# A change to a kernel

A Trainium2 kernel in Tile. Each change is traced through the code before it is run; then its result is given, and at the end why.

## The reference

~~~python
import numpy as np
import jax
import jax.numpy as jnp
def _softmax(x, axis=-1):
    return jax.nn.softmax(x, axis=axis)
def _gelu(x):
    return jax.nn.gelu(x, approximate=True)
def _silu(x):
    return jax.nn.silu(x)
def _sigmoid(x):
    return jax.nn.sigmoid(x)
def _layernorm(x, axis=-1, eps=1e-5):
    m = jnp.mean(x, axis=axis, keepdims=True)
    v = jnp.var(x, axis=axis, keepdims=True)
    return (x - m) / jnp.sqrt(v + eps)
def _scatter_add(tgt, idx, src, axis=0):
    return tgt.at[idx].add(src)
def _segment_sum(src, seg, n):
    return jax.ops.segment_sum(src, seg, n)
kernel_name = 'mk_adj_preln_d2_adj_512_cae5a0'
def setup_inputs(seed: int = 0):
    np.random.seed(seed)
    _w = jnp.asarray
    def _rec_inputs():
        import jax
        import jax.numpy as jnp
        _gk = jax.random.key(seed)
        x = -0.0002928 + 1 * jax.random.normal(jax.random.fold_in(_gk, 1), (4096, 512), jnp.float32)
        _w = (1.0 + jnp.arange(4096, dtype=jnp.float32)) ** -0.5
        _w = _w / _w.mean()
        _pij = jnp.clip(0.000976562 * _w[:, None] * _w[None, :], 0.0, 1.0)
        _a = jax.random.uniform(jax.random.fold_in(_gk, 2), (4096, 4096)) < _pij
        _af = _a.astype(jnp.float32)
        adj = _af
        return x, adj
    x, adj = _rec_inputs()
    def _L0_gnn_setup():
        import jax, jax.numpy as jnp
        import numpy as np
        N = 8192
        D_IN = 512
        D_OUT = 512
        NEG_BIG = -9000000000000000.0
        key = jax.random.key(seed)
        kx, ka, kw, kb, kn, ke = jax.random.split(key, 6)
        x = jax.random.normal(kx, (N, D_IN), dtype=jnp.float32)
        adj = (jax.random.uniform(ka, (N, N)) > 0.9).astype(jnp.float32)
        stdv = 1.0 / np.sqrt(D_OUT)
        weight = jax.random.uniform(kw, (D_IN, D_OUT), minval=-stdv, maxval=stdv, dtype=jnp.float32)
        bias = jax.random.uniform(kb, (D_OUT,), minval=-stdv, maxval=stdv, dtype=jnp.float32)
        node_w = jax.random.uniform(kn, (D_IN, 1), minval=-1.0, maxval=1.0, dtype=jnp.float32)
        stdv_e = 1.0 / np.sqrt(D_IN)
        edge_w = jax.random.uniform(ke, (D_IN, D_IN), minval=-stdv_e, maxval=stdv_e, dtype=jnp.float32)
        return {'x': x, 'adj': adj, 'weight': weight, 'bias': bias, 'node_w': node_w, 'edge_w': edge_w}
    _L0_gnn_all = _L0_gnn_setup()
    _L0_gnn_in = {k: v for k, v in _L0_gnn_all.items() if k in ('weight', 'bias', 'node_w', 'edge_w', )}
    del _L0_gnn_all
    def _L1_gnn_setup():
        import jax, jax.numpy as jnp
        import numpy as np
        N, IN_DIM, H, D = (4096, 512, 8, 64)
        NEG = -1000000000.0
        key = jax.random.key(seed)
        k1, k2, k3, k4, k5, k6 = jax.random.split(key, 6)
        data = jax.random.normal(k1, (N, IN_DIM), dtype=jnp.float32)
        r = jax.random.uniform(k2, (N, N), dtype=jnp.float32)
        connectivity = jnp.where(r < 0.05, 0.0, NEG).astype(jnp.float32)
        lim_w = float(np.sqrt(6.0 / (IN_DIM + H * D)))
        W = jax.random.uniform(k3, (H * D, IN_DIM), jnp.float32, -lim_w, lim_w)
        b = jnp.zeros((H * D,), jnp.float32)
        lim_p = float(np.sqrt(6.0 / (H * D + 1)))
        src_proj = jax.random.uniform(k4, (1, H, D), jnp.float32, -lim_p, lim_p)
        trg_proj = jax.random.uniform(k5, (1, H, D), jnp.float32, -lim_p, lim_p)
        return {'data': data, 'connectivity': connectivity, 'W': W, 'b': b, 'src_proj': src_proj, 'trg_proj': trg_proj}
    _L1_gnn_all = _L1_gnn_setup()
    _L1_gnn_in = {k: v for k, v in _L1_gnn_all.items() if k in ('W', 'b', 'src_proj', 'trg_proj', )}
    del _L1_gnn_all
    return {
        "x": x,
        "adj": adj,
        "L0_gnn_weight": _L0_gnn_in["weight"],
        "L0_gnn_bias": _L0_gnn_in["bias"],
        "L0_gnn_node_w": _L0_gnn_in["node_w"],
        "L0_gnn_edge_w": _L0_gnn_in["edge_w"],
        "L1_gnn_W": _L1_gnn_in["W"],
        "L1_gnn_b": _L1_gnn_in["b"],
        "L1_gnn_src_proj": _L1_gnn_in["src_proj"],
        "L1_gnn_trg_proj": _L1_gnn_in["trg_proj"],
    }
def reference(x, adj, L0_gnn_weight, L0_gnn_bias, L0_gnn_node_w, L0_gnn_edge_w, L1_gnn_W, L1_gnn_b, L1_gnn_src_proj, L1_gnn_trg_proj):
    import jax
    import jax.numpy as jnp
    def _L0_gnn_ref(x, adj, weight, bias, node_w, edge_w):
        import jax, jax.numpy as jnp
        import numpy as np
        N = 8192
        D_IN = 512
        D_OUT = 512
        NEG_BIG = -9000000000000000.0
        node_att = jax.nn.softmax(x @ node_w, axis=0)
        h = x @ edge_w
        e = h @ h.T
        e = jnp.where(adj > 0, e, NEG_BIG)
        edge_att = jax.nn.softmax(e, axis=1)
        combined_att = node_att * edge_att
        support = x @ weight
        output = adj * combined_att @ support
        return output + bias
    def _L1_gnn_ref(data, connectivity, W, b, src_proj, trg_proj):
        import jax, jax.numpy as jnp
        import numpy as np
        N, IN_DIM, H, D = (4096, 512, 8, 64)
        NEG = -1000000000.0
        data1 = (data @ W.T + b).reshape(N, H, D)
        src = jnp.einsum('nhd,xhd->nh', data1, src_proj)
        trg = jnp.einsum('nhd,xhd->nh', data1, trg_proj)
        e = src.T[:, :, None] + trg.T[:, None, :]
        e = jnp.where(e >= 0, e, 0.01 * e)
        e = e + connectivity[None, :, :]
        scores = jax.nn.softmax(e, axis=-1)
        out = jnp.einsum('hnm,hmd->hnd', scores, data1.transpose(1, 0, 2))
        out = out.transpose(1, 0, 2).reshape(N, H * D)
        return out
    h = jnp.maximum(_layernorm(x, axis=-1), 0.0)
    x = x + _L0_gnn_ref(h, adj, L0_gnn_weight, L0_gnn_bias, L0_gnn_node_w, L0_gnn_edge_w)
    h = jnp.maximum(_layernorm(x, axis=-1), 0.0)
    x = x + _L1_gnn_ref(h, adj, L1_gnn_W, L1_gnn_b, L1_gnn_src_proj, L1_gnn_trg_proj)
    return x
~~~

## The kernel

This version passes the check below.

~~~python
from contextlib import ExitStack
import concourse.bass as bass
import concourse.tile as tile
from concourse import bass_isa, mybir
from concourse._compat import with_exitstack
from concourse.masks import make_identity
FP = mybir.dt.float32
AF = mybir.ActivationFunctionType
ALU = mybir.AluOpType
AX = mybir.AxisListType
PSUM = bass.MemoryType.PSUM
DRAM = bass.MemoryType.DRAM
P = 128
NEG_BIG = -9000000000000000.0
LOWEST = -3.0e38
EPS = 1e-5
SLOPE = 0.01
def row_bcast(ap, n, offset=0):
    return bass.AP(tensor=ap.tensor, offset=ap.offset + offset, ap=[[0, P], [1, n]])
@with_exitstack
def kernel_body(
    ctx: ExitStack,
    tc: tile.TileContext,
    x: bass.AP,
    adj: bass.AP,
    adj_t: bass.AP,
    weight: bass.AP,
    bias: bass.AP,
    node_w: bass.AP,
    edge_w: bass.AP,
    w1t: bass.AP,
    b1: bass.AP,
    src_proj: bass.AP,
    trg_proj: bass.AP,
    out: bass.AP,
):
    nc = tc.nc
    N, F = x.shape
    H, D = 8, 64
    HG, WL = 4, 1024
    WT = WL // P
    NT = N // P
    KC = F // P
    BL = 512
    NB = N // BL
    TB = BL // P
    const = ctx.enter_context(tc.tile_pool(name="const", bufs=1))
    dram = ctx.enter_context(tc.tile_pool(name="dram", bufs=1, space=DRAM))
    ident = const.tile([P, P], FP, name="ident")
    make_identity(nc, ident)
    eps = const.tile([P, 1], FP, name="eps")
    nc.vector.memset(eps, EPS)
    x1 = dram.tile([N, F], FP, name="x1")
    z_d = dram.tile([H * NT, P], FP, name="z_d")
    e_d = dram.tile([N, N], FP, name="e_d")
    mx_d = [dram.tile([TB, P], FP, name=f"mx_d{b}") for b in range(NB)]
    xb_d = dram.tile([N, F], FP, name="xb_d")
    big = ctx.enter_context(tc.tile_pool(name="l0", bufs=1))
    sup = big.tile([P, NT, F], FP, name="sup")
    na = big.tile([P, NT], FP, name="na")
    s_n = big.tile([P, H, NT], FP, name="s_n")
    t_m = big.tile([P, H, NT], FP, name="t_m")
    ones = big.tile([P, 1], FP, name="ones")
    nc.vector.memset(ones, 1.0)
    l0 = ExitStack()
    mid = l0.enter_context(tc.tile_pool(name="mid", bufs=1))
    rm = mid.tile([P, NT, NB], FP, name="rm")
    acc_z = mid.tile([P, BL], FP, name="acc_z")
    mb_0 = mid.tile([P, BL], FP, name="mb_0")
    first = ExitStack()
    hep = first.enter_context(tc.tile_pool(name="het", bufs=1))
    he_t = [hep.tile([P, KC, BL], FP, name=f"he_t{b}") for b in range(NB)]
    with tc.tile_pool(name="w0", bufs=1) as wp, tc.tile_pool(name="a0", bufs=2) as ap_, tc.tile_pool(
        name="a0s", bufs=8
    ) as sp, tc.tile_pool(name="a0p", bufs=2, space=PSUM) as pp, tc.manual_schedule():
        we = wp.tile([P, KC, F], FP, name="we")
        ws = wp.tile([P, KC, F], FP, name="ws")
        nw_b = wp.tile([P, F], FP, name="nw_b")
        nw = wp.tile([P, KC], FP, name="nw")
        bias_b = wp.tile([P, F], FP, name="bias_b")
        nc.sync.dma_start(nw, node_w)
        nc.scalar.dma_start(ws, weight.rearrange("(k p) f -> p k f", p=P))
        nc.scalar.dma_start(we, edge_w.rearrange("(k p) f -> p k f", p=P))
        nc.scalar.dma_start(bias_b, row_bcast(bias, F))
        pw = pp.tile([P, KC, P], FP, name="pt")
        for k in range(KC):
            nc.tensor.matmul(pw[:, k, :], nw[:, k:k + 1].to_broadcast([P, P]), ident, start=True, stop=True)
        nc.vector.tensor_copy(nw_b.rearrange("p (k q) -> p k q", k=KC), pw)
        lg = wp.tile([P, NT], FP, name="lg")
        xts, mvs, sds, hs, hts = {}, {}, {}, {}, {}
        def fetch(t):
            xts[t] = sp.tile([P, F], FP, name="xt")
            nc.sync.dma_start(xts[t], x[t * P:(t + 1) * P, :])
        def stats(t):
            st = sp.tile([P, 6], FP, name="st")
            nc.vector.bn_stats(st, xts[t])
            mvs[t] = sp.tile([P, 2], FP, name="mv")
            nc.vector.bn_aggr(mvs[t], st)
            sds[t] = sp.tile([P, 1], FP, name="sd")
            nc.scalar.activation(sds[t], mvs[t][:, 1:2], AF.Sqrt, bias=eps)
        def norm(t):
            rs = sp.tile([P, 1], FP, name="rs")
            nc.vector.reciprocal(rs, sds.pop(t))
            mr = sp.tile([P, 1], FP, name="mr")
            nc.vector.scalar_tensor_tensor(mr, mvs.pop(t)[:, 0:1], -1.0, rs, op0=ALU.mult, op1=ALU.mult)
            hs[t] = sp.tile([P, F], FP, name="h", bufs=5)
            nc.scalar.activation(hs[t], xts[t], AF.Relu, bias=mr, scale=rs)
        def turn(t):
            b, j = divmod(t, TB)
            if j == 0:
                hts[b] = ap_.tile([P, KC, BL], FP, name="h_t")
            h = hs.pop(t)
            pt = pp.tile([P, KC, P], FP, name="pt")
            for k in range(KC):
                nc.tensor.transpose(pt[:, k, :], h[:, k * P:(k + 1) * P], ident)
            hw = sp.tile([P, F], FP, name="hw", bufs=2)
            nc.vector.tensor_tensor_reduce(hw, h, nw_b, 1.0, 0.0, ALU.mult, ALU.add, lg[:, t:t + 1])
            nc.vector.tensor_copy(hts[b][:, :, j * P:(j + 1) * P], pt)
            xb = sp.tile([P, F], FP, name="xb", bufs=1)
            nc.gpsimd.tensor_tensor(xb, xts.pop(t), bias_b, ALU.add)
            nc.gpsimd.dma_start(xb_d[t * P:(t + 1) * P, :], xb)
        def support(t):
            b, j = divmod(t, TB)
            ps = pp.tile([P, F], FP, name="ps")
            for k in range(KC):
                nc.tensor.matmul(ps, hts[b][:, k, j * P:(j + 1) * P], ws[:, k, :],
                                 start=(k == 0), stop=(k == KC - 1))
            nc.vector.tensor_copy(sup[:, t, :], ps)
        def edges(b, d):
            pe = pp.tile([P, BL], FP, name="pe")
            for k in range(KC):
                nc.tensor.matmul(pe, we[:, k, d * P:(d + 1) * P], hts[b][:, k, :],
                                 start=(k == 0), stop=(k == KC - 1))
            nc.scalar.copy(he_t[b][:, d, :], pe)
        done = {fetch: 0, stats: 0, norm: 0}
        def upto(f, t):
            while done[f] < min(t + 1, NT):
                f(done[f])
                done[f] += 1
        def step(t):
            if t < NT:
                ahead = 0 if t < TB else 3
                for u in range(t, t + ahead + 1):
                    upto(fetch, u + 4)
                    upto(stats, u)
                    upto(norm, u)
                    upto(stats, u + 1)
                turn(t)
        for t in range(TB):
            step(t)
            if t > 0:
                support(t - 1)
        support(TB - 1)
        for b in range(NB):
            for j in range(TB):
                edges(b, j)
                step((b + 1) * TB + j)
            if b + 1 < NB:
                for j in range(TB):
                    support((b + 1) * TB + j)
        m1 = sp.tile([P, 1], FP, name="m1")
        nc.vector.tensor_reduce(m1, lg, AX.X, ALU.max)
        m2 = sp.tile([P, 1], FP, name="m2")
        nc.gpsimd.partition_all_reduce(m2, m1, P, bass_isa.ReduceOp.max)
        m3 = sp.tile([P, 1], FP, name="m3")
        nc.vector.tensor_scalar(m3, m2, -1.0, None, ALU.mult)
        s1 = sp.tile([P, 1], FP, name="s1")
        nc.scalar.activation(na, lg, AF.Exp, bias=m3, accum_out=s1)
        s2 = sp.tile([P, 1], FP, name="s2")
        nc.gpsimd.partition_all_reduce(s2, s1, P, bass_isa.ReduceOp.add)
        s3 = sp.tile([P, 1], FP, name="s3")
        nc.vector.reciprocal(s3, s2)
        nc.vector.tensor_scalar(na, na, s3, None, ALU.mult)
    def maxima(i, acc, psum, pool):
        mx = pool.tile([P, TB], FP, name="mx")
        nc.vector.tensor_reduce(mx, rm[:, i * TB:(i + 1) * TB, i:NB], AX.X, ALU.max)
        pc = psum.tile([P, TB, P], FP, name="pt")
        for j in range(TB):
            nc.tensor.transpose(pc[:, j, :], acc[:, j * P:(j + 1) * P], ident)
        cm = pool.tile([P, TB], FP, name="cm")
        nc.vector.tensor_reduce(cm, pc, AX.X, ALU.max)
        nc.vector.tensor_tensor(mx, mx, cm, ALU.max)
        yield
        pm = psum.tile([P, BL], FP, name="pt")
        nc.tensor.transpose(pm[:TB, 0:P], mx, ident)
        ms = pool.tile([TB, P], FP, name="ms")
        nc.vector.tensor_copy(ms, pm[:TB, 0:P])
        nc.gpsimd.dma_start(mx_d[i], ms)
    with tc.tile_pool(name="mx", bufs=1) as mxp, tc.tile_pool(name="b_a", bufs=6) as adjp, tc.tile_pool(
        name="b_e", bufs=4
    ) as esp, tc.tile_pool(name="b_m", bufs=2) as mkp, tc.tile_pool(name="b_s", bufs=2) as sp, tc.tile_pool(
        name="b_p", bufs=6, space=PSUM
    ) as p_e, tc.tile_pool(name="b_x", bufs=2, space=PSUM) as p_x, tc.manual_schedule():
        accs = [mxp.tile([P, BL], FP, name=f"acc{b}") for b in range(NB - 1)] + [acc_z]
        items = [(i, j, t) for i in range(NB) for j in range(i, NB) for t in range(i * TB, (i + 1) * TB)]
        loaded, masks = {}, {}
        def parts(i, j, t):
            w = (j + 1) * BL - t * P if j == i else BL
            return w, (j + 1) * BL - w, P if j == i else 0
        def load(i, j, t):
            w, lo, sk = parts(i, j, t)
            rows = slice(t * P, (t + 1) * P)
            ar = adjp.tile([P, BL], FP, name="ar")
            nc.sync.dma_start(ar[:, :w], adj[rows, lo:lo + w])
            ac = None
            if w > sk:
                ac = adjp.tile([P, BL], FP, name="ac")
                nc.sync.dma_start(ac[:, sk:w], adj_t[rows, lo + sk:lo + w])
            loaded[i, j, t] = ar, ac
        def mask(i, j, t):
            w, lo, sk = parts(i, j, t)
            ar, ac = loaded.pop((i, j, t))
            mk = mkp.tile([P, BL], FP, name="mk")
            nc.vector.tensor_scalar(mk[:, :w], ar[:, :w], 0.0, NEG_BIG, ALU.is_le, ALU.mult)
            mc = None
            if ac is not None:
                mc = mkp.tile([P, BL], FP, name="mc")
                nc.vector.tensor_scalar(mc[:, sk:w], ac[:, sk:w], 0.0, NEG_BIG, ALU.is_le, ALU.mult)
            masks[i, j, t] = mk, mc
        def scores(i, j, t):
            w, lo, sk = parts(i, j, t)
            mk, mc = masks.pop((i, j, t))
            pe = p_e.tile([P, BL], FP, name="pe")
            for k in range(KC):
                nc.tensor.matmul(pe[:, :w], he_t[i][:, k, (t % TB) * P:(t % TB + 1) * P], he_t[j][:, k, BL - w:],
                                 start=(k == 0), stop=(k == KC - 1))
            es = esp.tile([P, BL], FP, name="es")
            nc.scalar.copy(es[:, :w], pe[:, :w])
            nc.gpsimd.dma_start(e_d[t * P:(t + 1) * P, lo:lo + w], es[:, :w])
            nc.vector.tensor_tensor_reduce(mk[:, :w], pe[:, :w], mk[:, :w], 1.0, NEG_BIG, ALU.add, ALU.max,
                                           rm[:, t, j:j + 1])
            if mc is not None:
                acc = accs[j][:, BL - w + sk:]
                if t == 0:
                    nc.vector.tensor_tensor(acc, pe[:, sk:w], mc[:, sk:w], ALU.add)
                else:
                    nc.vector.tensor_tensor(mc[:, sk:w], pe[:, sk:w], mc[:, sk:w], ALU.add)
                    nc.vector.tensor_tensor(acc, acc, mc[:, sk:w], ALU.max)
        nc.vector.memset(accs[0][:, 0:P], LOWEST)
        ends = {}
        for n in range(-6, len(items)):
            for f, ahead in ((load, 6), (mask, 1), (scores, 0)):
                if 0 <= n + ahead < len(items):
                    f(*items[n + ahead])
            if n >= 0:
                i, j, t = items[n]
                if j == NB - 1 and t % TB == TB - 1 and i < NB - 1:
                    ends[n + 2] = ends[n + 3] = maxima(i, accs[i], p_x, sp)
                next(ends.get(n, iter(())), None)
                if (i, j) == (1, 1) and t % TB == TB - 1:
                    nc.sync.dma_start(mb_0, row_bcast(mx_d[0], BL))
    first.close()
    with tc.tile_pool(name="c_a", bufs=11) as adjp, tc.tile_pool(name="c_b", bufs=4) as ebp, tc.tile_pool(
        name="c_e", bufs=9
    ) as etp, tc.tile_pool(name="c_w", bufs=3) as wkp, tc.tile_pool(name="c_t", bufs=3) as atp, tc.tile_pool(
        name="c_m", bufs=2
    ) as mxp, tc.tile_pool(name="c_o", bufs=4) as iop, tc.tile_pool(name="c_s", bufs=2) as sp, tc.tile_pool(
        name="c_p", bufs=1, space=PSUM
    ) as p_o, tc.tile_pool(name="c_q", bufs=3, space=PSUM) as p_t, tc.tile_pool(
        name="c_r", bufs=1, space=PSUM
    ) as p_r, tc.manual_schedule():
        steps = [(b, m) for b in range(NB) for m in range(NT)]
        blk = {}
        src, aj, ex, at = {}, {}, {}, {}
        def rows_of(m):
            return slice(m * P, (m + 1) * P)
        def load(b, m):
            cols = slice(b * BL, (b + 1) * BL)
            if m == 0:
                mb = mxp.tile([P, BL], FP, name="mb") if b else mb_0
                if b:
                    nc.gpsimd.dma_start(mb, row_bcast(mx_d[b], BL))
                blk[b] = [mb, None, None, None]
            if m // TB == b:
                if m % TB == 0:
                    eb = ebp.tile([P, TB, BL], FP, name="eb")
                    for i in range(TB):
                        q = (m + i) * P
                        nc.sync.dma_start(eb[:, i, i * P:], e_d[q:q + P, q:(b + 1) * BL])
                        src[b, m + i] = eb
            elif m // TB < b:
                et = etp.tile([P, BL], FP, name="et")
                nc.sync.dma_start(et, e_d[rows_of(m), cols])
                src[b, m] = et
            elif m % TB == 0:
                eb = ebp.tile([P, TB, BL], FP, name="eb")
                nc.sync.dma_start(eb, e_d[cols, m * P:m * P + BL].rearrange("(j p) f -> p j f", p=P))
                for i in range(TB):
                    src[b, m + i] = eb
            a = adjp.tile([P, BL], FP, name="a")
            nc.sync.dma_start(a, adj_t[rows_of(m), cols])
            aj[b, m] = a
        def turn(b, m):
            i = m % TB
            n = TB if m // TB > b else i if m // TB == b else 0
            eb = src[b, m]
            parts = []
            if n > 0:
                pt = p_t.tile([P, BL], FP, name="pt")
                for j in range(n):
                    nc.tensor.transpose(pt[:, j * P:(j + 1) * P], eb[:, j, i * P:(i + 1) * P], ident)
                parts.append((slice(0, n * P), pt))
            if n < TB:
                parts.append((slice(n * P, BL), eb[:, i, :] if m // TB == b else eb))
            src[b, m] = parts
        def exps(b, m):
            mk = wkp.tile([P, BL], FP, name="mk")
            nc.vector.tensor_scalar(mk, aj[b, m], 0.0, NEG_BIG, ALU.is_le, ALU.mult)
            d = wkp.tile([P, BL], FP, name="d")
            for cs, part in src.pop((b, m)):
                nc.vector.tensor_tensor(d[:, cs], part[:, cs], blk[b][0][:, cs], ALU.subtract)
            nc.vector.tensor_tensor(d, d, mk, ALU.add)
            e = wkp.tile([P, BL], FP, name="ex")
            nc.scalar.activation(e, d, AF.Exp)
            ex[b, m] = e
        def weigh(b, m):
            e = ex[b, m]
            w = atp.tile([P, BL], FP, name="at")
            nc.vector.tensor_tensor(w, e, aj.pop((b, m)), ALU.mult)
            at[b, m] = w
            if m == 0:
                return
            if m == 1:
                racc = mxp.tile([P, BL], FP, name="racc")
                blk[b][1] = racc
                nc.gpsimd.tensor_tensor(racc, ex.pop((b, 0)), e, ALU.add)
            else:
                racc = blk[b][1]
                nc.gpsimd.tensor_tensor(racc, racc, e, ALU.add)
            del ex[b, m]
        def gather(b, m):
            if m == 0:
                blk[b][2] = [p_o.tile([P, F], FP, name=f"po{j}") for j in range(TB)]
                blk[b][3] = []
            if m == TB * 2:
                for j in range(TB):
                    xt = iop.tile([P, F], FP, name="xt")
                    nc.sync.dma_start(xt, xb_d[rows_of(b * TB + j), :])
                    blk[b][3].append(xt)
            mb, racc, po, xts = blk[b]
            last = m == NT - 1
            if last:
                rs = p_r.tile([P, TB], FP, name="rs")
                for j in range(TB):
                    nc.tensor.matmul(rs[:, j:j + 1], racc[:, j * P:(j + 1) * P], ones, start=True, stop=True)
            w = at.pop((b, m))
            for j in range(TB):
                nc.tensor.matmul(po[j], w[:, j * P:(j + 1) * P], sup[:, m, :], start=(m == 0), stop=last)
            if last:
                for j in range(TB):
                    oc = iop.tile([P, F], FP, name="oc")
                    if b < NB - 1:
                        nc.scalar.copy(oc, po[j])
                    left.append((b * TB + j, oc if b < NB - 1 else po[j], oc, rs if j == 0 else None, xts[j]))
        left, scale = [], {}
        def finish():
            t, acc, oc, rs, xt = left.pop(0)
            b, j = divmod(t, TB)
            if j == 0:
                sc = sp.tile([P, TB], FP, name="sc")
                nc.vector.reciprocal(sc, rs)
                nc.vector.tensor_tensor(sc, sc, na[:, b * TB:(b + 1) * TB], ALU.mult)
                scale[b] = sc
            nc.vector.scalar_tensor_tensor(oc, acc, scale[b][:, j:j + 1], xt, op0=ALU.mult, op1=ALU.add)
            nc.gpsimd.dma_start(x1[rows_of(t), :], oc)
        wt = {}
        xl, mvs, sds, hs, hts, vps = {}, {}, {}, {}, {}, {}
        def heads(ap):
            return ap.rearrange("p (h d) -> p h d", h=H)
        def w_fetch():
            wt["w1"] = ebp.tile([P, TB, BL], FP, name="eb")
            nc.scalar.dma_start(wt["w1"], w1t.rearrange("(k p) f -> p k f", p=P))
            for key, ap in (("b", b1), ("s", src_proj), ("t", trg_proj)):
                wt[key] = adjp.tile([P, BL], FP, name="a")
                nc.scalar.dma_start(wt[key], row_bcast(ap, F))
        def fetch(t):
            xl[t] = etp.tile([P, BL], FP, name="et")
            nc.sync.dma_start(xl[t], x1[rows_of(t), :])
        def stats(t):
            st = sp.tile([P, 6], FP, name="st", bufs=4)
            nc.vector.bn_stats(st, xl[t])
            mvs[t] = sp.tile([P, 2], FP, name="mv", bufs=6)
            nc.vector.bn_aggr(mvs[t], st)
            sds[t] = sp.tile([P, 1], FP, name="sd", bufs=6)
            nc.scalar.activation(sds[t], mvs[t][:, 1:2], AF.Sqrt, bias=eps)
        def norm(t):
            rs = sp.tile([P, 1], FP, name="ri", bufs=4)
            nc.vector.reciprocal(rs, sds.pop(t))
            mr = sp.tile([P, 1], FP, name="mr", bufs=4)
            nc.vector.scalar_tensor_tensor(mr, mvs.pop(t)[:, 0:1], -1.0, rs, op0=ALU.mult, op1=ALU.mult)
            hs[t] = atp.tile([P, BL], FP, name="at")
            nc.scalar.activation(hs[t], xl.pop(t), AF.Relu, bias=mr, scale=rs)
        def turn_h(t):
            h = hs.pop(t)
            pt = p_t.tile([P, BL], FP, name="pt")
            for k in range(KC):
                nc.tensor.transpose(pt[:, k * P:(k + 1) * P], h[:, k * P:(k + 1) * P], ident)
            hts[t] = wkp.tile([P, BL], FP, name="d")
            nc.scalar.copy(hts[t], pt)
        def linear(t):
            h_t = hts.pop(t)
            vps[t] = p_o.tile([P, F], FP, name=f"po{t % TB}")
            for k in range(KC):
                nc.tensor.matmul(vps[t], h_t[:, k * P:(k + 1) * P], wt["w1"][:, k, :],
                                 start=(k == 0), stop=(k == KC - 1))
        prs = {}
        def values(t):
            v = sup[:, t, :]
            nc.vector.tensor_tensor(v, vps.pop(t), wt["b"], ALU.add)
            for key, name in (("t", "ex"), ("s", "mk")):
                prs[t, key] = wkp.tile([P, BL], FP, name=name)
                eng = nc.vector if t == NT - 1 and key == "t" else nc.gpsimd
                eng.tensor_tensor(prs[t, key], v, wt[key], ALU.mult)
        def logits(t, keys="ts"):
            for key in keys:
                dst = {"t": t_m, "s": s_n}[key]
                nc.vector.tensor_reduce(dst[:, :, t], heads(prs.pop((t, key))), AX.X, ALU.add)
        tm1 = sp.tile([P, H], FP, name="tm1", bufs=1)
        tmx = sp.tile([H, 1], FP, name="tmx", bufs=1)
        tmb = big.tile([P, H], FP, name="tmb")
        s_d = dram.tile([HG, WT, P], FP, name="s_d")
        end = len(steps)
        def tail(s):
            if s == -6:
                w_fetch()
            if -6 <= s and s + 6 < NT:
                fetch(s + 6)
            if s == -2:
                stats(0)
                stats(1)
                norm(0)
                stats(2)
                norm(1)
            if s >= 0:
                if 0 < s:
                    values(s - 1)
                if s + 2 < NT:
                    norm(s + 2)
                if s + 3 < NT:
                    stats(s + 3)
                if s == 0:
                    turn_h(0)
                if s + 1 < NT:
                    turn_h(s + 1)
                linear(s)
                if s > 1:
                    logits(s - 2)
                if s == WT + 2:
                    pt = p_t.tile([P, BL], FP, name="pt")
                    for h in range(HG):
                        nc.tensor.transpose(pt[:WT, h * P:(h + 1) * P], s_n[:, h, 0:WT], ident)
                    st = sp.tile([WT, HG, P], FP, name="s_t", bufs=1)
                    nc.vector.tensor_copy(st.rearrange("t h p -> t (h p)"), pt[:WT, :])
                    nc.gpsimd.dma_start(s_d.rearrange("h t p -> t h p"), st)
        stages = ((load, 8), (turn, 3), (exps, 2), (weigh, 1), (gather, 0))
        for s in range(-8, end):
            for f, ahead in stages:
                if 0 <= s + ahead < end:
                    f(*steps[s + ahead])
                if f is weigh:
                    if left and s % NT > 1:
                        finish()
                    tail(s - end)
                    if s == 3:
                        ending = maxima(NB - 1, acc_z, p_t, sp)
                    if s in (3, 4):
                        next(ending, None)
        while left:
            finish()
        for s in range(NT):
            tail(s)
        logits(NT - 2, "t")
        nc.vector.tensor_reduce(tm1, t_m[:, :, 0:NT - 1], AX.X, ALU.max)
        values(NT - 1)
        logits(NT - 1, "t")
        nc.vector.tensor_tensor(tm1, tm1, t_m[:, :, NT - 1], ALU.max)
        pt = p_t.tile([P, BL], FP, name="pt")
        nc.tensor.transpose(pt[:H, 0:P], tm1, ident)
        logits(NT - 2, "s")
        nc.vector.tensor_reduce(tmx, pt[:H, 0:P], AX.X, ALU.max)
        logits(NT - 1, "s")
        pb = p_t.tile([P, BL], FP, name="pt")
        nc.tensor.matmul(pb[:, 0:H], tmx.to_broadcast([H, P]), ident[:H, :H], start=True, stop=True)
        nc.vector.tensor_copy(tmb, pb[:, 0:H])
    l0.close()
    l1 = ctx.enter_context(tc.tile_pool(name="l1", bufs=1))
    va = sup.rearrange("p t (h d) -> p t h d", h=H)
    g_m = l1.tile([P, H, NT], FP, name="g_m")
    d_m = l1.tile([P, H, NT], FP, name="d_m")
    ngd_m = l1.tile([P, H // HG, NT], FP, name="ngd_m")
    ld_m = l1.tile([P, H // HG, NT], FP, name="ld_m")
    d0_m = l1.tile([P, H // 2, NT, 2], FP, name="d0_m")
    d0_0 = l1.tile([P, H // 2, P // 4], FP, name="d0_0")
    zo = l1.tile([P, 3], FP, name="zo")
    HV = WL // BL
    JT = BL // P
    Q = P // 4
    BY_DMA = [m for m in range(2, NT - 5) if m % 4 != 1]
    with tc.tile_pool(name="p", bufs=2) as prp, tc.tile_pool(name="e", bufs=3) as ep, tc.tile_pool(
        name="z", bufs=8
    ) as zp, tc.tile_pool(name="e3", bufs=2) as e3p, tc.tile_pool(name="rl", bufs=2) as rlp, tc.tile_pool(
        name="ac", bufs=2
    ) as acp, tc.tile_pool(name="io1", bufs=3) as iop, tc.tile_pool(name="os", bufs=1) as osp, tc.tile_pool(
        name="s1", bufs=1
    ) as sp, tc.tile_pool(name="p_x", bufs=1, space=PSUM) as p_x, tc.tile_pool(
        name="p_v", bufs=1, space=PSUM
    ) as p_v, tc.tile_pool(name="p_t1", bufs=1, space=PSUM) as p_t, tc.manual_schedule():
        groups = [(b, g) for b in range(N // WL) for g in range(H // HG)]
        steps = [(i, m) for i in range(len(groups)) for m in range(NT)]
        zs_, ra, ex, e3, rl, pr, acc, pv, late = {}, {}, {}, {}, {}, {}, {}, {}, {}
        ORDER = (3, 0, 1, 2)
        for t, val in ((d0_0, 0.0), (d0_m, 0.0), (zo[:, 0:2], 0.0), (zo[:, 2:3], 1.0)):
            nc.gpsimd.memset(t, val)
        def tables():
            for h in range(H):
                nc.scalar.activation(s_n[:, h, :], s_n[:, h, :], AF.Relu, bias=tmb[:, h:h + 1])
                if h % 3 == 2:
                    yield
            nc.scalar.activation(s_n, s_n, AF.Exp, scale=-(1.0 - SLOPE))
            yield
            s_f = s_n.rearrange("p h t -> p (h t)")
            for c in range(H * NT // P):
                pz = p_t.tile([P, P], FP, name="pt")
                nc.tensor.transpose(pz, s_f[:, c * P:(c + 1) * P], ident)
                yield
                zt = sp.tile([P, P], FP, name="zt")
                nc.scalar.copy(zt, pz)
                nc.gpsimd.dma_start(z_d[c * P:(c + 1) * P, :], zt)
            yield
        pick = sp.tile([P, 2, 4], FP, name="pick")
        row = ident.rearrange("p (r s) -> p s r", s=Q)
        nc.vector.tensor_copy(pick, row[:, 0:2, :])
        nc.vector.tensor_tensor(pick[:, 1, 0:HV], pick[:, 1, 0:HV], row[:, 2, HV:2 * HV], ALU.add)
        def zload(i, k):
            b, g = groups[i]
            zs_[i, k] = zp.tile([P, WL], FP, name="z")
            nc.sync.dma_start(zs_[i, k], row_bcast(z_d, WL, (g * HG + k) * N + b * WL))
        def load(i, m):
            b, g = groups[i]
            e = ep.tile([P, WL], FP, name="e")
            nc.sync.dma_start(e, adj_t[m * P:(m + 1) * P, b * WL:(b + 1) * WL])
            ra[i, m] = e
            if i + 1 < len(groups) and m in (20, 22, 24, 26):
                zload(i + 1, ORDER[(m - 20) // 2])
        def scale(i, m):
            if i < H // HG:
                for h in range(groups[i][1] * HG + 1, groups[i][1] * HG + 3):
                    nc.scalar.activation(va[:, m, h, :], va[:, m, h, :], AF.Copy, scale=d_m[:, h, m:m + 1])
        def exps(i, m):
            x_ = p_x.tile([P, WL], FP, name="ex")
            nc.scalar.activation(x_, ra.pop((i, m)), AF.Exp)
            ex[i, m] = x_
        def factors(i, m):
            last_exps(i, m)
            relus(i, m)
        def last_exps(i, m):
            h = groups[i][1] * HG
            x_ = e3p.tile([P, WL], FP, name="e3")
            nc.scalar.activation(x_, ra[i, m], AF.Exp, bias=ld_m[:, h // HG, m:m + 1])
            e3[i, m] = x_
        def relus(i, m):
            h = groups[i][1] * HG
            r = rlp.tile([P, WL], FP, name="rl")
            nc.scalar.activation(r, zs_[i, 0], AF.Relu, bias=ngd_m[:, h // HG, m:m + 1], scale=d_m[:, h, m:m + 1])
            rl[i, m] = r
        def weigh(i, m, order=ORDER):
            h = groups[i][1] * HG
            x_ = ex.pop((i, m))
            for k in order:
                w = prp.tile([P, WL], FP, name=f"pr{k}", bufs=2 if k in (1, 2) else 3)
                if k == 0:
                    nc.vector.scalar_tensor_tensor(w, rl.pop((i, m)), ngd_m[:, h // HG, m:m + 1], x_,
                                                   op0=ALU.subtract, op1=ALU.mult)
                else:
                    nc.vector.scalar_tensor_tensor(w, zs_[i, k], g_m[:, h + k, m:m + 1],
                                                   e3.pop((i, m)) if k == 3 else x_,
                                                   op0=ALU.max, op1=ALU.mult)
                pr[i, m, k] = w
            w = pr[i, m, 3]
            if m == 1:
                acc[i, 3] = acp.tile([P, WL], FP, name="acc3")
                nc.gpsimd.tensor_tensor(acc[i, 3], pr[i, 0, 3], w, ALU.add)
            elif 1 < m < NT - 1:
                nc.gpsimd.tensor_tensor(acc[i, 3], acc[i, 3], w, ALU.add)
            if m in BY_DMA:
                n = BY_DMA.index(m)
                if n < 2:
                    acc[i, 0, n] = acp.tile([P, WL], FP, name=f"acc0{n}", bufs=1)
                    nc.gpsimd.dma_start(acc[i, 0, n], pr[i, m, 0])
                else:
                    nc.gpsimd.dma_start(acc[i, 0, n % 2], pr[i, m, 0], accum_op=ALU.add)
        def gather(i, m):
            b, g = groups[i]
            last = m == NT - 1
            if m == 0:
                pv[i] = ([[p_v.tile([P, BL], FP, name=f"pv{c}{q}") for q in range(HV)] for c in range(2)],
                         p_v.tile([P, BL], FP, name="dn"))
            v, dn = pv[i]
            by_pe = [u for u in range(NT) if u not in BY_DMA]
            side = sum(u < m for u in by_pe) % 2
            for c, pair in enumerate(((3, 0), (1, 2))):
                for q in range(HV):
                    for r in (side, 1 - side):
                        k = pair[r]
                        for c0 in range(0, D, Q):
                            nc.tensor.matmul(v[c][q][r * D + c0:r * D + c0 + Q, :],
                                             va[:, m, g * HG + k, c0:c0 + Q],
                                             pr[i, m, k][:, q * BL:(q + 1) * BL], start=(m == 0), stop=last)
            def den(r, w, src, q, **fl):
                nc.tensor.matmul(dn[r * Q:r * Q + w.shape[1], :], w, src[:, q * BL:(q + 1) * BL], **fl)
            for r in (side, 1 - side):
                for q in range(HV):
                    hk = g * 2 + r
                    den(r * HV + q, d0_m[:, hk, m, :] if m else d0_0[:, hk, :], pr[i, m, r + 1], q,
                        start=(m == 0), stop=False)
            if m in by_pe:
                for q in range(HV):
                    den(side * HV + q, zo[:, 1 - side:3], pr[i, m, 0], q, start=False, stop=False)
            if last:
                for q in range(HV):
                    den(HV + q, zo[:, 1:3], pr[i, m, 3], q, start=False, stop=False)
                for q in range(HV):
                    den(q, zo[:, 1:3], acc[i, 0, 1], q, start=False, stop=False)
                for r, a in enumerate((acc[i, 0, 0], acc[i, 3])):
                    for q in range(HV):
                        den(r * HV + q, zo[:, 1:3], a, q, start=False, stop=True)
            for k in range(HG):
                pr.pop((i, m - 1, k), None)
            if last:
                os_ = [[osp.tile([P, BL], FP, name=f"os{c}{q}") for q in range(HV)] for c in range(2)]
                for c in range(2):
                    for q in range(HV):
                        nc.scalar.copy(os_[c][q], v[c][q])
                late[i] = os_, dn
        def denominators(i):
            os_, dn = late.pop(i)
            od = osp.tile([P, BL], FP, name="od")
            nc.scalar.copy(od, dn)
            yield os_
            pd = p_t.tile([P, JT, 2, 4], FP, name="pt")
            for j in range(JT):
                nc.tensor.matmul(pd[:, j, :, :].rearrange("p e r -> p (e r)"), od[:, j * P:(j + 1) * P],
                                 pick.rearrange("p e r -> p (e r)"), start=True, stop=True)
            yield
            rd = sp.tile([P, JT, 2, 4], FP, name="rd")
            nc.vector.reciprocal(rd, pd)
            yield rd
        def share(rd, t, r):
            q, j = divmod(t, JT)
            k = ORDER[r]
            e, r4 = (0, (k - 1) * HV + q) if k in (1, 2) else (1, (HV if k else 0) + q)
            return rd[:, j, e, r4:r4 + 1]
        def turn(os_, t, pt):
            q, j = divmod(t, JT)
            for c in range(2):
                nc.tensor.transpose(pt[:, 2 * c:2 * c + 2, :].rearrange("p k d -> p (k d)"),
                                    os_[c][q][:, j * P:(j + 1) * P], ident)
        def part(ap, i, t, n):
            b, g = groups[i]
            t += b * WT
            return ap[t * P:(t + n) * P, g * HG * D:(g + 1) * HG * D].rearrange("(j p) (h d) -> p j h d", p=P, h=HG)
        def finish(i):
            dens = denominators(i)
            os_ = next(dens)
            yield
            next(dens)
            yield
            rd = next(dens)
            pts, os2 = {}, {}
            for t in range(WT + 4):
                if 0 < t <= WT:
                    if t % 2:
                        o = iop.tile([P, 2, HG, D], FP, name="o")
                    for r, k in enumerate(ORDER):
                        nc.scalar.activation(o[:, (t - 1) % 2, k, :], pts[t - 1][:, r, :], AF.Copy,
                                             scale=share(rd, t - 1, r))
                    if t % 2 == 0:
                        nc.gpsimd.dma_start(o, part(x1, i, t - 2, 2), accum_op=ALU.add)
                        os2[t] = o
                if t - 3 in os2:
                    nc.sync.dma_start(part(out, i, t - 5, 2), os2[t - 3])
                if t < WT:
                    pts[t] = p_t.tile([P, HG, D], FP, name="pt")
                    turn(os_, t, pts[t])
                yield
        def finish_last(i):
            ys = [ep.tile([P, WT // 2, HG, D], FP, name="e") for _ in range(2)]
            for n in range(2):
                nc.sync.dma_start(ys[n], part(x1, i, n * WT // 2, WT // 2))
            yield
            dens = denominators(i)
            os_ = next(dens)
            pts = [p_v.tile([P, HG, D], FP, name=f"pv{c}{q}") for q in range(HV) for c in range(2)]
            xs = p_x.tile([P, 4, HG, D], FP, name="ex")
            pts += [xs[:, n, :, :] for n in range(4)]
            for t in range(4):
                turn(os_, t, pts[t])
            next(dens)
            for t in range(4, WT):
                turn(os_, t, pts[t])
            rd = next(dens)
            o = [prp.tile([P, WT // 2, HG, D], FP, name=f"pr{n + 1}") for n in range(2)]
            for t in range(WT):
                n, j = divmod(t, WT // 2)
                to, y = o[n][:, j, :, :], ys[n][:, j, :, :]
                if t % 3 == 1:
                    for r, k in enumerate(ORDER):
                        nc.scalar.activation(to[:, k, :], pts[t][:, r, :], AF.Copy, scale=share(rd, t, r))
                    nc.gpsimd.tensor_tensor(to, to, y, ALU.add)
                else:
                    for r, k in enumerate(ORDER):
                        nc.vector.scalar_tensor_tensor(to[:, k, :], pts[t][:, r, :], share(rd, t, r), y[:, k, :],
                                                       op0=ALU.mult, op1=ALU.add)
            for t in range(0, WT, 2):
                n, j = divmod(t, WT // 2)
                nc.sync.dma_start(part(out, i, t, 2), o[n][:, j:j + 2, :, :])
            yield
        load(0, 0)
        for k in ORDER:
            zs_[0, k] = zp.tile([P, WL], FP, name="z")
            nc.sync.dma_start(zs_[0, k], row_bcast(s_d, WL, k * WL))
        load(0, 1)
        load(0, 2)
        first_e = ra[0, 0]
        exps(0, 0)
        ra[0, 0] = first_e
        def row_factors(k):
            z = zs_[0, k]
            nc.vector.tensor_scalar(z, z, tmb[:, k:k + 1], 0.0, ALU.add, ALU.max)
            nc.scalar.activation(z, z, AF.Exp, scale=-(1.0 - SLOPE))
        row_factors(3)
        nc.vector.tensor_tensor(t_m, t_m, tmb.unsqueeze(2).to_broadcast([P, H, NT]), ALU.subtract)
        nc.vector.tensor_scalar(ld_m, t_m[:, HG - 1::HG, :], SLOPE, None, ALU.mult)
        nc.scalar.activation(g_m, t_m, AF.Exp, scale=1.0 - SLOPE)
        last_exps(0, 0)
        del ra[0, 0]
        nc.scalar.activation(d_m, t_m, AF.Exp, scale=SLOPE)
        for k in (1, 2, 0):
            row_factors(k)
        nc.vector.scalar_tensor_tensor(ngd_m, g_m[:, 0::HG, :], -1.0, d_m[:, 0::HG, :], op0=ALU.mult, op1=ALU.mult)
        relus(0, 0)
        for t, val in ((d0_0, 0.0), (d0_m, 0.0), (zo[:, 0:2], 0.0), (zo[:, 2:3], 1.0)):
            nc.gpsimd.memset(t, val)
        for g in range(H // HG):
            nc.gpsimd.tensor_copy(d0_m[:, 2 * g:2 * g + 2, :, 0], d_m[:, HG * g + 1:HG * g + 3, :])
        nc.gpsimd.tensor_copy(d0_0[:, :, 0], d0_m[:, :, 0, 0])
        weigh(0, 0, (3, 1, 2, 0))
        scale(0, 0)
        factors(0, 1)
        scale(0, 1)
        stages = ((load, 3), (exps, 1), (weigh, 1), (factors, 2), (scale, 2), (gather, 0))
        for s in range(len(steps)):
            for f, ahead in stages:
                if s + ahead < len(steps):
                    f(*steps[s + ahead])
            if s == 0:
                ending = tables()
            elif s % NT == 0:
                ending = finish(s // NT - 1)
            if s == len(steps) - 2:
                ending = finish_last(len(groups) - 1)
            next(ending, None)
        for _ in ending:
            pass
def kernel(**inputs):
    import numpy as np
    import concourse.bacc as bacc
    from concourse.bass_utils import run_bass_kernel_spmd
    def c(a):
        return np.ascontiguousarray(a)
    g = {k: np.asarray(v) for k, v in inputs.items()}
    arrays = {
        "x": c(g["x"]),
        "adj": c(g["adj"]),
        "adj_t": c(g["adj"].T),
        "weight": c(g["L0_gnn_weight"]),
        "bias": c(g["L0_gnn_bias"]),
        "node_w": c(g["L0_gnn_node_w"].reshape(-1, P).T),
        "edge_w": c(g["L0_gnn_edge_w"]),
        "w1t": c(g["L1_gnn_W"].T),
        "b1": c(g["L1_gnn_b"]),
        "src_proj": c(g["L1_gnn_src_proj"].reshape(-1)),
        "trg_proj": c(g["L1_gnn_trg_proj"].reshape(-1)),
    }
    arrays = {f"in_{k}_dram": v for k, v in arrays.items()}
    nc = bacc.Bacc("TRN2", target_bir_lowering=False, num_devices=1)
    args = [nc.dram_tensor(k, v.shape, mybir.dt.from_np(v.dtype), kind="ExternalInput").ap()
            for k, v in arrays.items()]
    args.append(nc.dram_tensor("out_0_dram", g["x"].shape, FP, kind="ExternalOutput").ap())
    with tile.TileContext(nc) as tc:
        kernel_body(tc, *args)
    r = run_bass_kernel_spmd(nc, [arrays], core_ids=[0])
    return r.results[0]["out_0_dram"]
~~~

## The check

Each version is built for the chip and then run in the instruction-level simulator with its race detector on. The run must end, and the outputs must be finite and agree with the reference within bounds. A version can fail by a data race, a semaphore race, a deadlock, NaN or inf, wrong values, a read of memory that it has not written, or a refusal by the build. The simulator fills memory that was never written with NaN and refuses most reads of bytes that still belong to an earlier tile. Tile gives a tile its slot at its first write; tiles of one tag take their slots in the order in which the code first writes them, while other ready work may be reordered; a deadlock over slots is found when the kernel is built.

## Change 1, to the kernel above

~~~diff
--- before.py
+++ after.py
@@ -68,8 +68,10 @@
     acc_z = mid.tile([P, BL], FP, name="acc_z")
     mb_0 = mid.tile([P, BL], FP, name="mb_0")
     first = ExitStack()
-    hep = first.enter_context(tc.tile_pool(name="het", bufs=1))
-    he_t = [hep.tile([P, KC, BL], FP, name=f"he_t{b}") for b in range(NB)]
+    he_t = []
+    for b in range(NB):
+        hep = first.enter_context(tc.tile_pool(name=f"het{b}", bufs=1))
+        he_t.append(hep.tile([P, KC, BL], FP, name=f"he_t{b}"))
     with tc.tile_pool(name="w0", bufs=1) as wp, tc.tile_pool(name="a0", bufs=2) as ap_, tc.tile_pool(
         name="a0s", bufs=8
     ) as sp, tc.tile_pool(name="a0p", bufs=2, space=PSUM) as pp, tc.manual_schedule():
@@ -81,7 +83,7 @@
         nc.sync.dma_start(nw, node_w)
         nc.scalar.dma_start(ws, weight.rearrange("(k p) f -> p k f", p=P))
         nc.scalar.dma_start(we, edge_w.rearrange("(k p) f -> p k f", p=P))
-        nc.scalar.dma_start(bias_b, row_bcast(bias, F))
+        nc.gpsimd.dma_start(bias_b, row_bcast(bias, F))
         pw = pp.tile([P, KC, P], FP, name="pt")
         for k in range(KC):
             nc.tensor.matmul(pw[:, k, :], nw[:, k:k + 1].to_broadcast([P, P]), ident, start=True, stop=True)
@@ -89,7 +91,7 @@
         lg = wp.tile([P, NT], FP, name="lg")
         xts, mvs, sds, hs, hts = {}, {}, {}, {}, {}
         def fetch(t):
-            xts[t] = sp.tile([P, F], FP, name="xt")
+            xts[t] = sp.tile([P, F], FP, name="xt", bufs=9)
             nc.sync.dma_start(xts[t], x[t * P:(t + 1) * P, :])
         def stats(t):
             st = sp.tile([P, 6], FP, name="st")
@@ -113,9 +115,9 @@
             pt = pp.tile([P, KC, P], FP, name="pt")
             for k in range(KC):
                 nc.tensor.transpose(pt[:, k, :], h[:, k * P:(k + 1) * P], ident)
-            hw = sp.tile([P, F], FP, name="hw", bufs=2)
+            nc.vector.tensor_copy(hts[b][:, :, j * P:(j + 1) * P], pt)
+            hw = sp.tile([P, F], FP, name="hw", bufs=1)
             nc.vector.tensor_tensor_reduce(hw, h, nw_b, 1.0, 0.0, ALU.mult, ALU.add, lg[:, t:t + 1])
-            nc.vector.tensor_copy(hts[b][:, :, j * P:(j + 1) * P], pt)
             xb = sp.tile([P, F], FP, name="xb", bufs=1)
             nc.gpsimd.tensor_tensor(xb, xts.pop(t), bias_b, ALU.add)
             nc.gpsimd.dma_start(xb_d[t * P:(t + 1) * P, :], xb)
@@ -139,18 +141,29 @@
                 done[f] += 1
         def step(t):
             if t < NT:
-                ahead = 0 if t < TB else 3
-                for u in range(t, t + ahead + 1):
-                    upto(fetch, u + 4)
-                    upto(stats, u)
-                    upto(norm, u)
-                    upto(stats, u + 1)
+                upto(fetch, t + 7)
+                upto(stats, t + 4)
+                upto(norm, t + 3)
                 turn(t)
-        for t in range(TB):
-            step(t)
-            if t > 0:
-                support(t - 1)
-        support(TB - 1)
+        upto(fetch, 7)
+        upto(stats, 1)
+        upto(norm, 0)
+        upto(stats, 2)
+        upto(norm, 1)
+        turn(0)
+        upto(stats, 3)
+        upto(norm, 2)
+        turn(1)
+        support(0)
+        upto(norm, 3)
+        turn(2)
+        support(1)
+        upto(stats, 5)
+        upto(norm, 4)
+        turn(3)
+        support(2)
+        upto(norm, 5)
+        support(3)
         for b in range(NB):
             for j in range(TB):
                 edges(b, j)
@@ -245,7 +258,7 @@
             if n >= 0:
                 i, j, t = items[n]
                 if j == NB - 1 and t % TB == TB - 1 and i < NB - 1:
-                    ends[n + 2] = ends[n + 3] = maxima(i, accs[i], p_x, sp)
+                    ends[n + 2] = ends[n + 5] = maxima(i, accs[i], p_x, sp)
                 next(ends.get(n, iter(())), None)
                 if (i, j) == (1, 1) and t % TB == TB - 1:
                     nc.sync.dma_start(mb_0, row_bcast(mx_d[0], BL))
@@ -496,15 +509,17 @@
     JT = BL // P
     Q = P // 4
     BY_DMA = [m for m in range(2, NT - 5) if m % 4 != 1]
-    with tc.tile_pool(name="p", bufs=2) as prp, tc.tile_pool(name="e", bufs=3) as ep, tc.tile_pool(
-        name="z", bufs=8
-    ) as zp, tc.tile_pool(name="e3", bufs=2) as e3p, tc.tile_pool(name="rl", bufs=2) as rlp, tc.tile_pool(
-        name="ac", bufs=2
-    ) as acp, tc.tile_pool(name="io1", bufs=3) as iop, tc.tile_pool(name="os", bufs=1) as osp, tc.tile_pool(
-        name="s1", bufs=1
-    ) as sp, tc.tile_pool(name="p_x", bufs=1, space=PSUM) as p_x, tc.tile_pool(
-        name="p_v", bufs=1, space=PSUM
-    ) as p_v, tc.tile_pool(name="p_t1", bufs=1, space=PSUM) as p_t, tc.manual_schedule():
+    with tc.tile_pool(name="p", bufs=2) as prp, tc.tile_pool(name="rl", bufs=2) as rlp, tc.tile_pool(
+        name="io1", bufs=3
+    ) as iop, tc.tile_pool(name="za", bufs=1) as zp0, tc.tile_pool(name="e3", bufs=2) as e3p, tc.tile_pool(
+        name="zb", bufs=1
+    ) as zp1, tc.tile_pool(name="e", bufs=3) as ep, tc.tile_pool(name="ac", bufs=2) as acp, tc.tile_pool(
+        name="os", bufs=1
+    ) as osp, tc.tile_pool(name="s1", bufs=1) as sp, tc.tile_pool(
+        name="p_x", bufs=1, space=PSUM
+    ) as p_x, tc.tile_pool(name="p_v", bufs=1, space=PSUM) as p_v, tc.tile_pool(
+        name="p_t1", bufs=1, space=PSUM
+    ) as p_t, tc.manual_schedule():
         groups = [(b, g) for b in range(N // WL) for g in range(H // HG)]
         steps = [(i, m) for i in range(len(groups)) for m in range(NT)]
         zs_, ra, ex, e3, rl, pr, acc, pv, late = {}, {}, {}, {}, {}, {}, {}, {}, {}
@@ -533,7 +548,7 @@
         nc.vector.tensor_tensor(pick[:, 1, 0:HV], pick[:, 1, 0:HV], row[:, 2, HV:2 * HV], ALU.add)
         def zload(i, k):
             b, g = groups[i]
-            zs_[i, k] = zp.tile([P, WL], FP, name="z")
+            zs_[i, k] = (zp1 if i % 2 else zp0).tile([P, WL], FP, name=f"z{k}")
             nc.sync.dma_start(zs_[i, k], row_bcast(z_d, WL, (g * HG + k) * N + b * WL))
         def load(i, m):
             b, g = groups[i]
@@ -703,21 +718,26 @@
             for t in range(WT):
                 n, j = divmod(t, WT // 2)
                 to, y = o[n][:, j, :, :], ys[n][:, j, :, :]
-                if t % 3 == 1:
+                if t % 2:
                     for r, k in enumerate(ORDER):
                         nc.scalar.activation(to[:, k, :], pts[t][:, r, :], AF.Copy, scale=share(rd, t, r))
-                    nc.gpsimd.tensor_tensor(to, to, y, ALU.add)
                 else:
                     for r, k in enumerate(ORDER):
                         nc.vector.scalar_tensor_tensor(to[:, k, :], pts[t][:, r, :], share(rd, t, r), y[:, k, :],
                                                        op0=ALU.mult, op1=ALU.add)
+                if t % 2 == 0 and t:
+                    n, j = divmod(t - 1, WT // 2)
+                    to, y = o[n][:, j, :, :], ys[n][:, j, :, :]
+                    nc.vector.tensor_tensor(to, to, y, ALU.add)
+            nc.vector.tensor_tensor(o[1][:, WT // 2 - 1, :, :], o[1][:, WT // 2 - 1, :, :],
+                                    ys[1][:, WT // 2 - 1, :, :], ALU.add)
             for t in range(0, WT, 2):
                 n, j = divmod(t, WT // 2)
                 nc.sync.dma_start(part(out, i, t, 2), o[n][:, j:j + 2, :, :])
             yield
         load(0, 0)
         for k in ORDER:
-            zs_[0, k] = zp.tile([P, WL], FP, name="z")
+            zs_[0, k] = zp0.tile([P, WL], FP, name=f"z{k}")
             nc.sync.dma_start(zs_[0, k], row_bcast(s_d, WL, k * WL))
         load(0, 1)
         load(0, 2)
~~~

### Trace

1. The hunks in order.
 - `he_t`: one pool `het` of eight tiles becomes eight pools `het0`..`het7` of one tile each, all entered on `first`.
 - `bias_b`: its load moves from the scalar queue to the gpsimd queue.
 - `xt`: `bufs=9` where the pool default was 8.
 - `turn` of the first phase: the copy of `pt` comes before the reduce, and `hw` goes from `bufs=2` to 1.
 - `step` and the prelude: a new order of `fetch`, `stats`, `norm`, `turn` and `support`.
 - `ends`: the second trip of `maxima` moves from `n + 3` to `n + 5`. This touches `ms`, `mx_d[i]`, PSUM tag `pt` of `p_x`, and `mb_0`.
 - Last phase pools: reordered, with `z` split into `za` and `zb`, tags `z0`..`z3`.
 - `finish_last`: the add of `y` moves from gpsimd to vector, one tile late.
 - The first `zs_[0, k]` come from `zp0`.

2. `he_t`. Each tile is KC*BL*4 = 4*512*4 = 8192 bytes per partition, eight of them 64 KiB, as before. All eight pools live until `first.close()`, and the last readers are the matmuls of `scores`, emitted before it. Same bytes, same lifetime.

3. `bias_b` on gpsimd. The first reader is `nc.gpsimd.tensor_tensor(xb, xts.pop(t), bias_b, ALU.add)` in `turn(0)`. The DMA is emitted earlier and the tile is tracked, so the reader waits on the DMA's semaphore. A row broadcast with the same dtype on both sides is an ordinary SWDGE load.

4. `xt` and `hw` space. One `xt` more is +2048 bytes and one `hw` less is -2048 bytes, net zero. With a single `hw`, each `tensor_tensor_reduce` overwrites the previous dead output on the same engine; only `lg[:, t:t + 1]` is read later.

5. Do the nine `xt` slots allow the new order? The prelude fetches tiles 0..7, eight of nine. `step(4)` runs `upto(fetch, 11)`, so tile 11 needs tile 2's slot, freed by the gpsimd add of `turn(2)`, already emitted. A middle trip, `step(16)`: tile 23 needs tile 14's slot, last used in `turn(14)`. At the end `min(t + 1, NT)` stops the fetches. No slot cycle.

6. `h` has five slots. Before `turn(t)`, norms reach t+3, so tiles t..t+3 are live, four of them; tile t+3 takes the slot of t-2, already turned. The prelude has `norm(5)` after `turn(3)`. Each `norm(t)` finds its `sds[t]`: `stats` reaches 1, 2, 3, 5 before `norm` 0, 1, 2 and 3, 4, 5. `sd` and `mv` have eight slots and at most a few live. Each `support(t)` follows `turn(t)`. This part closes.

7. `ends`, by hand. With NB = 8 and TB = 4, row i of `items` has (8 - i)*4 entries: 32, 28, 24, 20, 16, 12, 8, 4, in all 144. The rows end at n = 31, 59, 83, 103, 119, 131, 139, 143. The first trip of `maxima(i)` runs at n+2 and stops at `yield`; the second, holding `nc.gpsimd.dma_start(mx_d[i], ms)`, now runs at n+5.

8. Row 0: n = 31, so the trips are at 33 and 36. Who reads `mx_d[0]`, and when? The line `if (i, j) == (1, 1) and t % TB == TB - 1:` holds for i = j = 1, t = 7. Row 1 begins at index 32 with (1, 1) and t = 4, 5, 6, 7, so t = 7 is n = 35. There `nc.sync.dma_start(mb_0, row_bcast(mx_d[0], BL))` is emitted. Under the old `n + 3` the write was at 34, before it. Now the write is at 36, one trip after the read. Program order has the read first, so nothing makes the read wait for the write; Tile derives dependencies from that order and would see at most a write after a read. No other line writes `mx_d[0]`. The load therefore reads a DRAM tile that has no first write yet.

9. Row 6: n = 139, so the trips are at 141 and 144. The loop is `range(-6, len(items))`, whose last n is 143. `ends[144]` is never looked up and nothing drains `ends` afterwards. The transpose of `mx`, the copy to `ms` and the write of `mx_d[6]` are never emitted. Later `load(6, 0)` issues `nc.gpsimd.dma_start(mb, row_bcast(mx_d[b], BL))` with b = 6, a second read of a tile that nobody writes. Rows 1..5 are fine: row 5's second trip is at 136. No two rows share a key: 133 and 136 for row 5, 141 and 144 for row 6. Row 7 is done by the later `ending`, at s = 3 and 4.

10. Last phase pools. `za` and `zb` hold four tags each with one slot, 4 KiB per tile, 32 KiB in all, equal to eight `z` slots. `zload(i + 1, k)` takes the opposite parity's pool, whose earlier user, group i-1, has finished its `weigh` calls by m = 20 of group i. The first loads use `zp0`, matching i = 0. Closed.

11. `finish_last`. Odd t go through `nc.scalar.activation` into `to`; the vector add for t-1 follows at t = 2, 4, 6, covering 1, 3, 5. The line after the loop covers t = 7, as `o[1][:, WT // 2 - 1]` with WT = 8 is index 3 of the second half. Even t have the add fused. Every slice is added once, all operands of the adds are in SBUF, and the out DMAs come after them. Closed.

12. Weighing. Both faults come from `n + 5`. The one met first is certain on every schedule: `mb_0` is loaded from `mx_d[0]` at n = 35 while its only write is emitted at n = 36. The second, the missing `mx_d[6]`, is just as certain but later. NaN would follow from either if the read went through, yet the read itself of unwritten DRAM comes earlier. The forecast is a failure by a read of memory that was never written.

Verdict before the run: it reads memory that it has not written, or goes out of bounds (chance of passing: 2 in 100).

### Result

The version produced NaN or inf.

~~~text
NonfiniteError: mx_d0_70 has 65536 nan elements, 100%
~~~

## Trying a fix

Step 8 found it: mx_d0_70 is mx_d[0], and its row broadcast over 128 partitions of 512 gives the 65536 NaN elements. The second key must reach 35 and, for step 9, 143; n + 4 does both and still delays the trip.

~~~diff
--- before.py
+++ after.py
@@ -259,5 +259,5 @@
                 i, j, t = items[n]
                 if j == NB - 1 and t % TB == TB - 1 and i < NB - 1:
-                    ends[n + 2] = ends[n + 5] = maxima(i, accs[i], p_x, sp)
+                    ends[n + 2] = ends[n + 4] = maxima(i, accs[i], p_x, sp)
                 next(ends.get(n, iter(())), None)
                 if (i, j) == (1, 1) and t % TB == TB - 1:
~~~

The second trips now fall at 35 for row 0 and 143 for row 6. At 35 the call of next stands above the load of mb_0, so the write precedes the read and Tile adds the wait; 143 is the last n of the loop. No keys collide and no tile is added. The margin is exactly zero at both ends. The remaining risk is a fault in the last phase that the NaN hid. Chance of passing: 91 in 100.

The patched version passed the check.

The run confirms `n + 4`: with the writes at 35 and 143 the check passes (the patched version was not run on a chip). It cures both faults and gives up one of the two added trips. "The second key must reach 35 and, for step 9, 143" is wrong if read as a minimum: 35 and 143 are the latest keys that serve rows 0 and 6, and 34 and 142 did before. Keeping `n + 5` would need a later `mb_0` load and some way to have row 6's second trip still emitted, for example a drain of `ends`. No hunk was tested alone.

## Why change 1 failed

The rule is from the code and the check's text: dependencies follow program order, so nothing makes an earlier read wait for a later write, and unwritten memory is NaN. In the passing kernel `ends[n + 3]` put row 0's write at 34, before the read at 35, and row 6's at 142, inside the loop.

For the second fault the rule is Python's: a generator left suspended at `yield` emits nothing more, so a key past the last n leaves its write out of the kernel.

The result on a chip could be harmed too: `mb_0` would hold whatever lay in that DRAM, and block 0's exponentials subtract it. The later division by the sums in `rs` cancels a wrong shift only while the shifted exponentials neither overflow nor underflow.

The trace in hindsight. Step 8 decided it, and its trip numbers hold. The message reports NaN, not a read of unwritten memory, so the forecast of step 12 and the verdict name the wrong outcome: the check met the unwritten tile as its NaN fill. The words "yet the read itself of unwritten DRAM comes earlier" are not refuted, as the message names the source tile of that read. Step 6, if it means `stats` 5 before `norm` 3, is false in "`stats` reaches 1, 2, 3, 5 before `norm` 0, 1, 2 and 3, 4, 5": `upto(norm, 3)` comes before `upto(stats, 5)` and rests on `stats(3)`, so its conclusion holds. Step 9's missing `mx_d[6]` is a real second fault by the code, its own symptom not run; the patched version does not have it. Step 11's "all operands of the adds are in SBUF" holds only for the `tensor_tensor` adds: the fused ones read `pts[t]` from PSUM, as they did before the change. The patched version leaves the other hunks of the change as they were, so the doubts of steps 2 to 6, 10 and 11 are settled for the simulator, for the hunks taken together.

To carry over. When a write is moved to a later trip of a hand-scheduled loop, compute the trip numbers of the write and of each read of that buffer, check that the write is still emitted before every read that needs it (in the same trip, by the order of the lines), and check that the last trip still lies inside the loop's range.
